# A change to a kernel

A Trainium2 kernel in raw Bass. Each change is traced through the code before it is run; then its result is given, and at the end why.

## The inputs

The reference program's inputs, by name, type and shape:

~~~text
x: float32 [4, 1024, 256]
ctx_768: float32 [4, 77, 192]
mask_BxS2_bk0: bool [4, 77]
L0_xattn_ln_x_g: float32 [192]
L0_xattn_ln_x_b: float32 [192]
L0_xattn_ln_l_g: float32 [256]
L0_xattn_ln_l_b: float32 [256]
L0_xattn_qn_g: float32 [64]
L0_xattn_kn_g: float32 [64]
L0_xattn_Wq: float32 [256, 256]
L0_xattn_Wkv: float32 [512, 192]
L0_xattn_Wlkv: float32 [512, 256]
L0_xattn_Wo: float32 [256, 256]
L0_xattn_bo: float32 [256]
L0_ffn_gate_w: float32 [64, 256]
L0_ffn_gate_bias: float32 [64]
L0_ffn_w_gate: float32 [64, 256, 128]
L0_ffn_w_up: float32 [64, 256, 128]
L0_ffn_w_down: float32 [64, 128, 256]
~~~

## The kernel

This version passes the check below. Parts that the changes do not touch are left out, as marked.

~~~python
from contextlib import ExitStack
import numpy as np
import concourse.bass as bass
from concourse import mybir
F32 = mybir.dt.float32
F32R = mybir.dt.float32r
BF16 = mybir.dt.bfloat16
U32 = mybir.dt.uint32
I32 = mybir.dt.int32
U8 = mybir.dt.uint8
ALU = mybir.AluOpType
ACT = mybir.ActivationFunctionType
AX = mybir.AxisListType
P = 128
B, S, D = 4, 1024, 256
NCTX, DCTX = 77, 192
H, DH = 4, 64
PR = H // 2
TPB = S // P
QT = 4
QW = QT * P
NKT = TPB + 1
NCP = NCTX + 1
NK = S + NCP
VW = DH + 1
VP = 3 * DH
NSC = 3
E, TOPK, G, TG, CAP = 64, 8, 8, 4, 256
EG = E // G
I = 128
ROUTE_SCALE = 2.5
NTOK = B * S
DUMP = CAP
ROW = D + 1 + E
LN_EPS = 1e-5
RMS_EPS = 1e-8
BIG = 1e30
MAGIC = 0x5F3759DF
SIDE = 3
RING = 8
JOIN_PARTS = 8
W_FREE = (16, 22, 39)
W_BUFS = W_FREE[-1]
NPR = 3
KEY_PAIRS = (NKT + 1) // 2
NORMED = {(B - 1, 1): ((0, 2), (2, 4))}
CHOSEN = {}
def key_order(b):
    return (0, 1, 2, 3, 4, 5, 6, 7, TPB) if b == 0 else (4, 5, 6, 7, 0, 1, 2, 3, TPB)
COST = {"z": {"act": 0.6}, "ln_turn": {"pe": 0.25, "act": 0.95}, "qk": {"pe": 1.75, "act": 1.2},
# ... lines 51 to 61 left out
SCORES, VALUES, COPIES = {"pe": 0.95, "act": 1.2}, {"pe": 1.75}, {"act": 2.4}
SLOT = 2.4
STATS_PIECES = 9
CHOICE = ("gates", "group_sums", "groups", "mask_groups", "bar_groups", "best", "replace", "chosen",
          "count", "pos", "slots", "slot_ids", "weights", "scale_weights")
CHOICE_TIME = {"gates": 0.9, "group_sums": 2.2, "groups": 0.85, "mask_groups": 1.4, "bar_groups": 0.45,
               "best": 0.75, "replace": 1.2, "chosen": 0.45, "count": 0.9, "pos": 0.9, "slots": 1.4, "slot_ids": 0.4,
               "weights": 1.2, "scale_weights": 0.65}
ENGINES = ("pe", "act", "dve", "pool", "sp")
UNITS = {"ln_turn": (1, "act"), "qk": (1, "act"), "v": (1, "act"), "q_turn": (1, "act"), "k_turn": (1, "act"),
         "max": (2, "dve"), "max_ctx": (1, "dve"), "qb": (2, "act"), "proj": (1, "dve"), "hn_turn": (1, "act"),
         "logits": (1, "act"), "pos": (1, "dve")}
PATIENCE = 0.3
FILLS = 4
HALF_SCATTERS = 16 * QT * TOPK
PHASE = 2 * NKT * PR
KEY_PACE = 4
ROOM = 1
START = -60
class Plan:
    def __init__(self):
        self.tasks, self.steps, self.blocks = [], [], []
        self.slots, self.load, self.at, self.newest, self.last_scatter = {}, {}, {}, {}, 0
        order = [(b, x, pr) for b in range(B) for x in range(2) for pr in range(PR)]
        n_slots = PHASE * 2 * B
        for g in range(n_slots):
# ... lines 88 to 91 left out
        self.maxima((0, 0, 0), START, -3)
        for n, blk in enumerate(order[1:]):
            self.scales(order[n], 2 * NKT * (n + 1))
        self.put(("residual", 0, 0), 0)
        for b in range(B):
# ... lines 97 to 106 left out
        for g in range(START, 0):
            for t in self.slots.get(g, ()):
                self.add(*t)
        self.add("scores", *order[0], 0)
        for g in range(n_slots):
            n, kt = g // 2, g // 2 % NKT
            if g % 2 == 0 and n + 1 < NKT * len(order):
                self.add("scores", *order[(n + 1) // NKT], (n + 1) % NKT)
            if g % 2:
# ... lines 116 to 124 left out
        rows_made = [self.row_tasks(B - 1, 1, *tiles) for tiles in NORMED[(B - 1, 1)]]
# ... lines 126 to 131 left out
    def fill(self, g, cost):
        for e, c in cost.items():
            at = g
            while c > 0:
                have = self.load.get((e, at), 0.0)
                part = min(c, max(SLOT - have, 0.0))
                self.load[(e, at)] = have + part
                c -= part
                at += 1
    def put(self, t, first, after=(), room=ROOM):
        first = max([first, self.newest.get(t[0], first)] + [self.at[k] + hop for k, hop in after])
        cost = COST[t[0]]
        def over(g):
            return max([0.0] + [self.load.get((e, g), 0.0) + c - SLOT for e, c in cost.items()])
        g = min(range(first, first + room + 1), key=over)
        self.slots.setdefault(g, []).append(t)
        for e, c in cost.items():
            self.load[(e, g)] = self.load.get((e, g), 0.0) + c
        self.at[t] = self.newest[t[0]] = g
        return g
    def chain(self, tasks, first, after=(), pace=0):
        for n, t in enumerate(tasks):
            self.put(t, first + int(pace * n), after)
            after = [(t, 0 if n + 1 < len(tasks) and set(COST[tasks[n + 1][0]]) == set(COST[t[0]]) else 1)]
        return after
    def scales(self, blk, first):
        self.chain([("scale", *blk, q) for q in range(2)], first + 1, pace=2)
    def stats(self, b, first):
        self.put(("x_next", b), first, [(("z", b - 1, TPB), 1)])
        self.chain([("stats", b, n) for n in range(STATS_PIECES)], first, [(("x_next", b), 4)])
    def keys(self, b, first, free, pace):
        begin = max(first, self.at[("stats", b, STATS_PIECES - 1)] + 1 if b else first)
        for pair in range(KEY_PAIRS):
# ... lines 165 to 193 left out
        after = [(("neg", *self.last_blk), 1)] if first > 0 else []
# ... lines 195 to 215 left out
    def add(self, kind, *args):
        if kind == "scores":
            self.steps.append(args)
            if args[3] == 0:
                self.blocks.append(args[:3])
        self.tasks.append((kind, *args))
    def row_tasks(self, b, x, q0, q1):
        out = [("proj", b, x, t) for t in range(q0, q1)]
        out += [("hn_scale", b, x, n, q0, q1) for n in range(4)]
        out += [("hn", b, x, t) for t in range(q0, q1)]
        for t in range(q0, q1):
            out.append(("hn_turn", b, x, t))
            if t > q0:
                out.append(("logits", b, x, t - 1))
        return out + [("logits", b, x, q1 - 1)]
    def route_tasks(self, b, x):
        out = [t for tiles in NORMED.get((b, x), ((0, QT),)) for t in self.row_tasks(b, x, *tiles)]
        last = out.index(("hn", b, x, QT - 1))
        out[last + 1:last + 1] = [("store", b, x), ("residual", b, 1) if x == 0 else ("residual", b + 1, 0)]
        for part in CHOSEN.get((b, x), ((0, QT),)):
            out += [(kind, b, x, *part) for kind in CHOICE]
        return out
    def normed_with(self, b, x, q):
        return next(k for k in NORMED.get((b, x), ((0, QT),)) if k[0] <= q < k[1])
    def needs(self, t):
        kind = t[0]
        def made(b, j, each=NKT, of=1):
            return each * b + key_order(b).index(j) // of
        def tile_at(at):
            return at // NKT, key_order(at // NKT)[at % NKT]
        if kind in ("z", "ln_turn", "qk", "v", "q_turn", "k_turn"):
# ... lines 247 to 316 left out
        elif kind in ("max", "max_ctx"):
# ... lines 318 to 365 left out
        elif kind in CHOICE:
# ... lines 367 to 409 left out
        elif kind == "o_copy":
            n = self.block_no[t[1:]]
            done = [("values", *t[1:], NKT - 1, "pe")]
            if n:
                done += [("scale", *self.blocks[n - 1], q, "dve") for q in range(2)]
                if t[3] == 0:
                    done.append(("proj", *self.blocks[n - 1][:2], QT - 1, "pe"))
            yield "act", 2.4, done
            if t[2:] == (1, 1) or t[1:] == (B - 1, 0, PR - 1):
                yield "sp", 0.3, [("values", *t[1:], NKT - 1, "pe")]
        elif kind == "scale":
            yield "dve", 2.35, [("o_copy", *t[1:4], "act")]
    def normed(self, at):
        b, pair = at // KEY_PAIRS, at % KEY_PAIRS
        return ("norm_q" if pair < KEY_PAIRS - 1 else "norm", b, pair, "pool")
    def schedule(self):
        tasks = self.tasks
        self.block_no = {k: n for n, k in enumerate(self.blocks)}
        self.step_no = {k: n for n, k in enumerate(self.steps)}
        turns = [t for t in tasks if t[0] == "hn_turn"]
        self.rank = {t: n for n, t in enumerate(turns)}
        self.logits = [t for t in tasks if t[0] == "logits"]
        chosen = [t[1:] for t in tasks if t[0] == CHOICE[0]]
# ... lines 433 to 435 left out
        for n, t in enumerate(tasks):
            parts = list(self.needs(t))
            for e, time, done in parts:
                if e == "pe" and t[0] in UNITS:
                    done = done + [(*k, -time) for other, _, need in parts if other == UNITS[t[0]][1] for k in need
                                   if k != (*t, "pe") and type(k[-1]) is str]
                queues[e].setdefault(t[0], []).append((n, t, time, done))
        for e in ENGINES:
            for k in queues[e].values():
                k.reverse()
        end, free = {("stats", 0, STATS_PIECES - 1, "dve"): 16.5}, dict.fromkeys(ENGINES, 0.0)
        self.order = {e: [] for e in ENGINES}
        banks = [None] * SIDE
        filled = 0
        self.units = []
        def ready(e, n, t, time, done):
            at = free[e]
            for k in done:
                late = 0.06
                if type(k[-1]) is float:
                    k, late = k[:-1], k[-1]
                if k not in end:
                    return None
                at = max(at, end[k] + late)
            if e == "pe" and t[0] in UNITS:
                for i in range(UNITS[t[0]][0]):
                    last = banks[(filled + i) % SIDE]
                    if last:
                        if last not in end:
                            return None
                        at = max(at, end[last] + 0.06)
            return at
        best = {}
        while any(queues[e] for e in ENGINES):
            for e in ENGINES:
                if e in best:
                    continue
                can = [(ready(e, *k[-1]), k[-1]) for k in queues[e].values()]
                can = [k for k in can if k[0] is not None]
                if can:
                    soon = min(k[0] for k in can)
                    best[e] = min((k for k in can if k[0] <= soon + PATIENCE), key=lambda k: k[1][0])
            e = min(best, key=lambda k: best[k][0])
            at, (n, t, time, done) = best[e]
            queues[e][t[0]].pop()
            if not queues[e][t[0]]:
                del queues[e][t[0]]
            free[e] = end[(*t, e)] = at + time
            self.order[e].append(t)
            if e == "pe" and t[0] in UNITS:
                count, by = UNITS[t[0]]
                for i in range(count):
                    banks[filled % SIDE] = (*t, by)
                    filled += 1
                self.units += [t] if count == 1 else [(*t, i) for i in range(count)]
            best = {}
        self.end = end
def build(nc, a, out):
    with ExitStack() as ctx:
        def sem(name):
            return ctx.enter_context(nc.semaphore(name))
        slot_rows = nc.dram_tensor("slot_rows", [E * CAP, ROW], F32).ap()
        odd_sum = nc.dram_tensor("odd_sum", [NTOK + DUMP, D], F32).ap()
        names = ["x_loaded", "ctx_loaded", "wqkv_in", "wkvx_in", "qk_g_in", "misc_in", "mask_loaded", "mask_made",
                 "const_made", "empty_made", "pads_made", "filled", "vec_step", "pool_step", "stats_done", "z_made", "unit_full",
                 "emptied_act", "emptied_vec", "squares_summed", "rs_made", "normed", "hi_made", "lo_made", "ql_made",
                 "kb_copied0", "kb_copied1", "neg_made", "scores_full", "probs_made", "values_done",
                 "o_copied", "o_scaled", "xres_loaded", "xres_based", "x2_stored", "hn_scaled", "hn_made", "sel_made",
                 "slots_made", "rows_made", "scattered0", "scattered1",
                 *[f"w_early{n}" for n in range(3)], *[f"w_loaded{n}" for n in range(W_BUFS)],
                 *[f"x_in{n}" for n in range(RING)], "rows_turned", "turned_copied", "gate_up", "silu_made", "h_made",
                 "y_full", "y_made", "added0", "added1", "joined"]
        program(nc, a, out, slot_rows, odd_sum, {n: sem(n) for n in names}, ctx)
def rsqrt(v, link, x, shifted, y, t, pieces=range(4)):
    if 0 in pieces:
        link(v.tensor_scalar(shifted, x.bitcast(U32), 1, None, ALU.logical_shift_right))
        link(v.tensor_scalar(y.bitcast(I32), shifted, -1.0, float(MAGIC), ALU.mult, ALU.add))
    for n in pieces:
        if n > 0:
            link(v.scalar_tensor_tensor(t, y, -0.5, y, ALU.mult, ALU.mult))
            link(v.tensor_tensor(t, t, x, ALU.mult))
            link(v.scalar_tensor_tensor(y, t, 1.5, y, ALU.add, ALU.mult))
def layernorm_stats(v, link, s, m, b, piece):
    eps_v, scale, scale2, half, shifted = (m[n] for n in ("st_v", "ln_s", "st_r", "st_t", "st_i"))
    mean, var = m["mv"][:, :, 0], m["mv"][:, :, 1]
    lat = slice(0, TPB)
    if piece < 3:
        if piece == 0:
            v.wait_ge(s["x_loaded"], 16 * (b + 1))
            v.wait_ge(s["ctx_loaded"], 16 * (b + 1))
        for j in range(3 * piece, 3 * piece + 3):
            src = m["xin"][:, j, :] if j < TPB else m["xctx"][:]
            rj = P if j < TPB else NCTX
            i = v.bn_stats(m["bn"][0:rj, j, :], src)
        link(i)
    elif piece == 3:
        for j in range(NKT):
            rj = P if j < TPB else NCTX
            i = v.bn_aggr(m["mv"][0:rj, j, :], m["bn"][0:rj, j, :])
        link(i)
    elif piece == 4:
        link(v.tensor_scalar(eps_v[:], var, LN_EPS, None, ALU.add))
        rsqrt(v, link, eps_v[:], shifted[:], scale[:], half[:], (0, 1))
    elif piece == 5:
        rsqrt(v, link, eps_v[:], shifted[:], scale[:], half[:], (2, 3))
    elif piece == 6:
        link(v.tensor_tensor(eps_v[:, lat], scale[:, lat], scale[:, lat], ALU.mult))
        link(v.tensor_tensor(eps_v[:, lat], eps_v[:, lat], var[:, lat], ALU.mult))
        link(v.tensor_scalar(eps_v[:, lat], eps_v[:, lat], LN_EPS, None, ALU.add))
        rsqrt(v, link, eps_v[:, lat], shifted[:, lat], scale2[:, lat], half[:, lat], (0,))
    elif piece == 7:
        rsqrt(v, link, eps_v[:, lat], shifted[:, lat], scale2[:, lat], half[:, lat], (1, 2))
    else:
        rsqrt(v, link, eps_v[:, lat], shifted[:, lat], scale2[:, lat], half[:, lat], (3,))
        link(v.tensor_tensor(scale[:, lat], scale[:, lat], scale2[:, lat], ALU.mult))
        v.scalar_tensor_tensor(m["ln_nb"][:], mean, -1.0, scale[:], ALU.mult, ALU.mult).then_inc(s["stats_done"], 1)
def program(nc, a, out, slot_rows, odd_sum, s, ctx):
    def sb(name, shape, dt=F32):
        return ctx.enter_context(nc.sbuf_tensor(name, shape, dt))
    with ExitStack() as first:
        def sb_first(name, shape, dt=F32):
            return first.enter_context(nc.sbuf_tensor(name, shape, dt))
        pool_mem = sb_first("pool", [P, PR * NKT * VP + TPB * D + 4 * 2 * D])
        K = [sb_first("K0", [P, H, NK], F32R), sb_first("K1", [P, H, NK], F32R)]
        Q0, Q1 = sb_first("Q0", [P, H, QW], F32R), [sb_first("Q1a", [P, H, QW], F32R), sb_first("Q1b", [P, H, QW], F32R)]
        QL0 = sb_first("QL0", [P, H, QT, VW], F32R)
# ... lines 562 to 571 left out
        wkvx = sb_first("wkvx_s", [DCTX // 2, 2, 2 * D])
        rows = [sb_first("rows0", [P, QT, ROW]), sb_first("rows1", [P, QT, ROW])]
        reused = (pool_mem, *K, Q0, *Q1, QL0, *QL1, V1, probs, oT, xres, sq, st, Kb, *qbT, wqkv, wkvx, *rows)
        sizes = [int(np.prod(k.shape[1:])) for k in reused]
    (pool_2, K0_2, K1_2, Q0_2, Q1a_2, Q1b_2, QL0_2, QL1a_2, QL1b_2, V1_2, probs_2, oT_2, xres_2, sq_2, st_2,
     Kb_2, qbT0_2, qbT1_2, wqkv_2, wkvx_2, rows0_2, rows1_2) = (
# ... lines 578 to 585 left out
    gam = sb("gam", [P, H, DH])
    ident = sb("ident", [P, P])
    tri = sb("tri", [P, P], BF16)
    ones = sb("ones_b", [P, P], BF16)
# ... lines 590 to 593 left out
    V = [pool_mem[:, 0:x_at].rearrange("p (g t d) -> p g t d", g=PR, t=NKT), V1[:]]
# ... lines 595 to 619 left out
    hi4, lo4 = (rep[:, :, k:k + 32].rearrange("p q (g e) -> p q g e", g=G) for k in (0, 32))
    hi2, lo2, mid2 = (key[:, :, k:k + 16].rearrange("p q (g e) -> p q g e", g=G) for k in (0, 16, 32))
    hi1, lo1, mid1 = (sel[:, :, k:k + 8].rearrange("p q (g e) -> p q g e", g=G) for k in (0, 8, 16))
    gs, pen = (sb(n, [P, QT, G]) for n in ("gs", "pen"))
    gm8, v8, k8, adj = (sb(n, [P, QT, 8]) for n in ("gm8", "v8", "k8", "adj"))
    g4, gr = sb("g4", [P, QT, 8]), sb("gr", [P, QT, 8])
    selb = sb("selb", [P, QT, E], BF16)
    carry = sb("carry", [P, QT + 1, E], BF16)
    wden = sb("wden", [P, QT])
    slot_idx = [sb("slot_idx0", [P, QT, 8], U32), sb("slot_idx1", [P, QT, 8], U32)]
    ps_s = ctx.enter_context(nc.psum_tensor("ps_s", [P, NSC, QW], F32))
    ps_o = ctx.enter_context(nc.psum_tensor("ps_o", [P, 2, QW], F32))
    ps_u = ctx.enter_context(nc.psum_tensor("ps_u", [P, SIDE, 512], F32))
    m = locals()
    def parts(t, count, size):
        return [t[:, size * n:size * (n + 1)] for n in range(count)]
    w_at = parts(pool_2, 8, 3 * D) + parts(K0_2, 5, 3 * D) + parts(Q1a_2, 2, 3 * D) + parts(QL1a_2, 1, 3 * D)
    w_at += parts(Q0_2, 2, 3 * D) + parts(QL0_2, 1, 3 * D) + parts(sq_2, 1, 3 * D) + parts(st_2, 2, 3 * D)
    w_at += parts(K1_2, 5, 3 * D) + parts(Kb_2, 5, 3 * D) + parts(probs_2, 4, 3 * D) + parts(Q1b_2, 2, 3 * D)
# ... lines 639 to 644 left out
    silu, hid = parts(xres_2, 4, CAP)[0:2], parts(xres_2, 4, CAP)[2:4]
    row_ids = sb("row_ids", [P, RING, 2], U32)
    ps_x, ps_g, ps_y = (k.rearrange("p b (t q) -> p b t q", t=2) for k in (ps_s[:, 0:2], ps_u[:, 0:2], ps_o[:, 0:2]))
    slots_dram = slot_rows.rearrange("(e p t) r -> e p t r", p=P, t=2)
    plan = Plan()
    units, steps, blocks = plan.units, plan.steps, plan.blocks
    unit_no = {u: i for i, u in enumerate(units)}
    step_no = {u: i for i, u in enumerate(steps)}
    block_no = {u: i for i, u in enumerate(blocks)}
    logit_units = [u for u in units if u[0] == "logits"]
    turn_units = [u for u in units if u[0] == "hn_turn"]
    pos_units = [u for u in units if u[0] == "pos"]
    scaled_no = {(t[4], *t[1:3]): n for n, t in enumerate(t for t in plan.tasks if t[0] == "hn_scale" and t[3] == 3)}
    part_no = {(*u[1:3], q): n for n, u in enumerate(pos_units) for q in range(u[3], u[4])}
    def owner(u):
        return "vec" if UNITS[u[0]][1] == "dve" else "act"
    emptied = [0] * len(units)
    for e in ("act", "dve"):
        n = 0
        for t in plan.order[e]:
            if t[0] in UNITS and UNITS[t[0]][1] == e:
                for u in [t] if UNITS[t[0]][0] == 1 else [(*t, i) for i in range(2)]:
                    n += 1
                    emptied[unit_no[u]] = n
    def bank(u):
        return ps_u[:, unit_no[u] % SIDE, :]
    def wait_full(eng, u):
        eng.wait_ge(s["unit_full"], unit_no[u] + 1)
    def wait_empty(eng, u):
        eng.wait_ge(s["emptied_" + owner(u)], emptied[unit_no[u]])
    def wait_block(eng, blk):
        eng.wait_ge(s["values_done"], NKT * (block_no[blk] + 1))
    def rows_of(j):
        return P if j < TPB else NCTX
    def queries(b, x):
        return (Q0, QL0) if x == 0 else (Q1[b % 2], QL1[b % 2])
    quarters = st[:].rearrange("p c a (g e) d -> p (c a g) (e d)", e=2).rearrange("p k (f d) -> p k f d", f=4)
    def raw_pairs(at):
        return raw[:, at % 2].rearrange("p c a (g e) d -> p (c a g) e d", e=2)
    def made(b, j, each=NKT, of=1):
        return each * b + key_order(b).index(j) // of
    def of_tiles(pair):
        return slice(0, 4 * PR) if pair < KEY_PAIRS - 1 else slice(2 * PR, 3 * PR)
    def ql_count(at):
        return (KEY_PAIRS - 1) * (at // KEY_PAIRS) + min(at % KEY_PAIRS + 1, KEY_PAIRS - 1)
    def keys_of(pair):
        return slice(2 * PR, of_tiles(pair).stop)
    def norms(r, at, pair):
        flat = r[:, at % 2].rearrange("p c a h -> p (c a h)")
        return flat if pair < KEY_PAIRS - 1 else flat[:, 2 * H:3 * H]
# ... lines 695 to 697 left out
    with ExitStack() as inner, nc.Block() as block:
        inner.enter_context(nc.allow_non_contiguous_dma(reason="small constants"))
        @block.sync
        def _(sp):
            def fill_slots(half):
                mine = slice(half * E // 2, (half + 1) * E // 2)
                sp.dma_start(slot_rows.rearrange("(e p t) r -> p e (t r)", p=P, t=2)[:, mine, :],
                             empty.rearrange("p t r -> p (t r)").unsqueeze(1).to_broadcast([P, E // 2, 2 * ROW])
                             ).then_inc(s["filled"], 16)
            def copy_kb(b, pr):
                for h in range(2 * pr, 2 * pr + 2):
                    high = slice(0, DH) if h % 2 == 0 else slice(DH, 2 * DH)
                    sp.dma_start(Kb[0:DH, h, 0:NK].bitcast(F32), K[b % 2][high, h, :].bitcast(F32)
                                 ).then_inc(s[f"kb_copied{pr}"], 16)
            sp.dma_start(xin, x_dram[0]).then_inc(s["x_loaded"], 16)
            sp.dma_start(xctx[:], a["ctx"][0]).then_inc(s["ctx_loaded"], 16)
            for dst, src in ((ln_g, a["ln_g"]), (ln_b, a["ln_b"]), (wqkv, a["wqkv"])):
                sp.dma_start(dst[:], src).then_inc(s["wqkv_in"], 16)
            sp.dma_start(qk_g[:], a["qk_g"].to_broadcast([P, 2 * DH])).then_inc(s["qk_g_in"], 16)
            for dst, src in ((lx_g, a["lx_g"]), (lx_b, a["lx_b"]), (wkvx, a["wkvx"])):
                sp.dma_start(dst[:], src).then_inc(s["wkvx_in"], 16)
            sp.dma_start(mask_u8[:], a["mask_col"].rearrange("b n o -> n (b o)")).then_inc(s["mask_loaded"], 16)
            sp.dma_start(mask_row8[:], a["mask_row"].rearrange("b o n -> o b n")).then_inc(s["mask_loaded"], 16)
            sp.dma_start(bo[:], a["bo"].to_broadcast([P, D])).then_inc(s["misc_in"], 16)
            sp.dma_start(gate_bias[:], a["gate_bias"].to_broadcast([P, E])).then_inc(s["misc_in"], 16)
            sp.dma_start(wo[:], a["wo"]).then_inc(s["misc_in"], 16)
            sp.dma_start(gate[:], a["gate"]).then_inc(s["misc_in"], 16)
            sp.wait_ge(s["empty_made"], 1)
            fill_slots(0)
            for t in plan.order["sp"]:
                kind = t[0]
                if kind == "kv_done":
                    b = t[1]
                    wait_empty(sp, ("k_turn", b, NKT - 1))
                    if b:
                        wait_block(sp, (b - 1, 1, 0))
                    copy_kb(b, 0)
                    if b == 0:
                        copy_kb(0, 1)
                        fill_slots(1)
                        sp.dma_start(out[NTOK:NTOK + DUMP, :].rearrange("(p t) d -> p t d", t=2),
                                     rows[1][:, 0:2, 0:D]).then_inc(s["filled"], 16)
                        sp.dma_start(odd_sum.rearrange("(p t) d -> p t d", p=P),
                                     rows[1][:, 0:1, 0:D].to_broadcast([P, (NTOK + DUMP) // P, D])
                                     ).then_inc(s["filled"], 16)
                elif kind == "o_copy" and t[2:] == (1, 1):
                    b = t[1]
                    if b + 1 < B:
                        wait_block(sp, t[1:])
                        copy_kb(b + 1, 1)
                    if b == B - 2:
                        sp.wait_ge(s["z_made"], NKT * B)
                        sp.wait_ge(s["lo_made"], KEY_PAIRS * B)
                        sp.wait_ge(s["ql_made"], (KEY_PAIRS - 1) * B)
                        for e in range(W_FREE[0]):
                            sp.dma_start(w_at[e], a["wexp"][e]).then_inc(s["w_early0"], 16)
                elif kind == "o_copy" and t[1:] == (B - 1, 0, PR - 1):
                    wait_block(sp, t[1:])
                    sp.wait_ge(s["squares_summed"], NKT * B)
# ... lines 757 to 769 left out
                elif kind == "x_next":
                    b = t[1]
                    sp.wait_ge(s["z_made"], NKT * b)
                    sp.dma_start(xin, x_dram[b]).then_inc(s["x_loaded"], 16)
                    sp.dma_start(xctx[:], a["ctx"][b]).then_inc(s["ctx_loaded"], 16)
            wait_block(sp, (B - 1, 1, PR - 1))
            for e in range(W_FREE[1], W_FREE[2]):
                sp.dma_start(w_at[e], a["wexp"][e]).then_inc(s["w_early2"], 16)
            def load_rows(e):
                sp.dma_start(xr[e % RING], slots_dram[e]).then_inc(s[f"x_in{e % RING}"], 16)
            for x in range(2):
                sp.wait_ge(s[f"scattered{x}"], B * HALF_SCATTERS)
            sp.wait_ge(s["x2_stored"], 16 * 2 * B)
            for e in range(RING):
                load_rows(e)
            for e in range(RING, E):
                sp.wait_ge(s["y_made"], e - RING + 1)
                load_rows(e)
                later = e - RING + W_BUFS
# ... lines 789 to 791 left out
        def _(pool):
            n_pool = 0
            def link(ins):
                nonlocal n_pool
                n_pool += 1
                ins.then_inc(s["pool_step"], 1)
                pool.wait_ge(s["pool_step"], n_pool)
            link(pool.memset(ident[:], 0.0))
            pool.affine_select(out=ident[:], in_=ident[:], compare_op=ALU.not_equal, fill=1.0, base=0,
                               pattern=[[-1, P]], channel_multiplier=1).then_inc(s["const_made"], 1)
            pool.memset(rows[1][:], 0.0)
            link(pool.memset(empty, 0.0))
            pool.iota(empty[:, :, D:D + 1], pattern=[[P, 2], [0, 1]], base=NTOK, channel_multiplier=1,
                      allow_small_or_imprecise_dtypes=True).then_inc(s["empty_made"], 1)
            pool.wait_ge(s["empty_made"], 1)
# ... lines 807 to 818 left out
            def scatter(b, x, q, k):
                n = part_no[(b, x, q)]
                if k == 0:
                    pool.wait_ge(s["slots_made"], n + 1)
                    pool.wait_ge(s["rows_made"], n + 1)
                    pool.wait_ge(s["hn_made"], QT * (2 * b + x) + q + 1)
                    pool.wait_ge(s["filled"], 16 * FILLS)
                pool.indirect_dma_start(
                    out=slot_rows, out_offset=bass.IndirectOffsetOnAxis(ap=slot_idx[x][:, q, k:k + 1], axis=0),
                    in_=rows[x][:, q, :], in_offset=None, bounds_check=E * CAP - 1,
                    oob_is_err=False).then_inc(s[f"scattered{x}"], 16)
            for t in plan.order["pool"]:
                kind = t[0]
                if kind == "norm":
                    b, pair = t[1:]
                    at = KEY_PAIRS * b + pair
                    rows_ = raw[:, at % 2].rearrange("p c a h d -> p (c a h) d")
                    if pair == KEY_PAIRS - 1:
                        rows_ = rows_[:, 2 * H:3 * H, :]
                    y = norms(rs_y, at, pair)
                    pool.wait_ge(s["rs_made"], at + 1)
                    i = pool.tensor_tensor(rows_, rows_, y.unsqueeze(2).to_broadcast([P, y.shape[1], DH]), ALU.mult)
                    if pair == KEY_PAIRS - 1:
                        i.then_inc(s["normed"], 1)
                    else:
                        link(i)
                elif kind == "norm_q":
# ... lines 846 to 848 left out
                    if at == 0:
                        pool.wait_ge(s["pads_made"], 2)
                    pool.tensor_tensor(mine, mine, gam[:].rearrange("p h d -> p (h d)").unsqueeze(1).to_broadcast(
                        [P, 2, H * DH]), ALU.mult).then_inc(s["normed"], 1)
                elif kind == "lo":
# ... lines 854 to 877 left out
                        pool.wait_ge(s["misc_in"], 16 * 4)
                    pool.wait_ge(s["xres_loaded"], 16 * (2 * b + x + 1))
                    for j in range(QT):
                        pool.tensor_tensor(xres[:, j, :], xres[:, j, :], bo[:], ALU.add
                                           ).then_inc(s["xres_based"], 1)
                elif kind == "scat":
                    scatter(*t[1:])
            for e in range(E):
                pool.wait_ge(s["y_made"], e + 1)
                if e >= 2:
                    pool.wait_ge(s[f"added{e % 2}"], 32 * (e // 2))
                for t in range(2):
                    pool.indirect_dma_start(
                        out=(out, odd_sum)[e % 2],
                        out_offset=bass.IndirectOffsetOnAxis(ap=row_ids[:, e % RING, t:t + 1], axis=0),
                        in_=y_out[e % RING][:, t, :], in_offset=None, bounds_check=NTOK + DUMP - 1, oob_is_err=True,
                        compute_op=ALU.add).then_inc(s[f"added{e % 2}"], 16)
            for parity in range(2):
                pool.wait_ge(s[f"added{parity}"], 16 * E)
            out_v = out[0:NTOK, :].rearrange("(n p t) d -> n p (t d)", p=P, t=NTOK // P // JOIN_PARTS)
            odd_v = odd_sum[0:NTOK, :].rearrange("(n p t) d -> n p (t d)", p=P, t=NTOK // P // JOIN_PARTS)
            for n in range(JOIN_PARTS):
                pool.dma_start(out_v[n], odd_v[n], accum_op=ALU.add, max_dma_last_dim=4096).then_inc(s["joined"], 16)
            pool.wait_ge(s["joined"], 16 * JOIN_PARTS)
        @block.tensor
        def _(pe):
            def free_bank(u):
                if unit_no[u] >= SIDE:
                    wait_empty(pe, units[unit_no[u] - SIDE])
            pe.wait_ge(s["const_made"], 1)
            for t in plan.order["pe"]:
                kind = t[0]
                if t in unit_no:
                    free_bank(t)
                if kind == "ln_turn":
                    b, j = t[1:]
                    w, rj = (P, rows_of(j)) if j < TPB else (DCTX // 2, NCTX)
                    at = made(b, j)
                    pe.wait_ge(s["z_made"], at + 1)
                    for c in range(2):
                        i = pe.transpose(bank(t)[0:w, c * P:c * P + rj], z[0:rj, at % 2, c * w:(c + 1) * w],
                                         ident[0:rj, 0:rj])
                    i.then_inc(s["unit_full"], 1)
                elif kind in ("qk", "v"):
                    b, j = t[1:]
                    rj = rows_of(j)
                    at = made(b, j)
                    wait_empty(pe, ("ln_turn", b, j))
                    w = P if j < TPB else DCTX // 2
                    if b == 0 and kind == "qk" and j in (key_order(b)[0], TPB):
                        pe.wait_ge(s["wqkv_in" if j < TPB else "wkvx_in"], 16 * 3)
                    if kind == "qk":
# ... lines 930 to 939 left out
                elif kind in ("q_turn", "k_turn"):
# ... lines 941 to 947 left out
                    for h in range(H):
                        i = pe.transpose(bank(t)[:, h * P:h * P + rj], st[0:rj, c, key_order(b).index(j) % 2, h, :].bitcast(F32),
                                         ident[0:rj, 0:rj])
                    i.then_inc(s["unit_full"], 1)
                elif kind == "max":
# ... lines 953 to 1031 left out
                elif kind == "hn_turn":
                    b, x, tile = t[1:]
                    pe.wait_ge(s["hn_made"], QT * (2 * b + x) + tile + 1)
                    for c in range(2):
                        i = pe.transpose(bank(t)[:, c * P:(c + 1) * P], rows[x][:, tile, c * P:(c + 1) * P], ident[:])
                    i.then_inc(s["unit_full"], 1)
                elif kind == "logits":
# ... lines 1039 to 1048 left out
                    pe.wait_ge(s["sel_made"], n + 1)
                    first, end = t[3:]
                    for tile in range(first, end):
                        dst = bank(t)[:, tile * E:(tile + 1) * E]
                        pe.matmul(dst, tri[:], selb[:, tile, :], start=(tile == first), stop=False,
                                  skip_group_check=True)
                        i = pe.matmul(dst, ones[:], carry[:, tile, :], start=False, stop=(tile == end - 1),
                                      skip_group_check=True)
                    i.then_inc(s["unit_full"], 1)
            def turn(e):
                pe.wait_ge(s[f"x_in{e % RING}"], 16 * (e // RING + 1))
                if e >= 2:
                    pe.wait_ge(s["turned_copied"], e - 1)
                for k in range(2):
                    for t in range(2):
                        i = pe.transpose(ps_x[:, e % 2, k, t * P:(t + 1) * P], xr[e % RING][:, t, k * P:(k + 1) * P],
                                         ident[:])
                i.then_inc(s["rows_turned"], 1)
            def gate_up(e):
# ... lines 1068 to 1081 left out
            def down(e):
                pe.wait_ge(s["h_made"], e + 1)
                if e >= 2:
                    pe.wait_ge(s["y_made"], e - 1)
                for t in range(2):
                    i = pe.matmul(ps_y[:, e % 2, t, :], hid[e % 2][:, t * P:(t + 1) * P],
                                  w_at[e % W_BUFS][:, 4 * I:4 * I + D], start=True, stop=True)
                i.then_inc(s["y_full"], 1)
            turn(0)
            turn(1)
# ... lines 1092 to 1099 left out
        def _(act):
            for t in plan.order["act"]:
# ... lines 1102 to 1104 left out
                if kind == "z":
# ... lines 1106 to 1110 left out
                    if at >= 2:
                        wait_full(act, [u for u in units if u[0] == "ln_turn"][at - 2])
                    src = xin[:, j, :] if j < TPB else xctx[:]
                    act.activation(z[0:rj, at % 2, 0:w], src, ACT.Identity, scale=ln_s[0:rj, j:j + 1],
# ... lines 1115 to 1218 left out
                elif kind == "hn":
# ... lines 1220 to 1222 left out
                    if tile == 0:
                        if b == 0:
                            act.wait_ge(s["filled"], 16 * FILLS)
                        else:
                            act.wait_ge(s[f"scattered{x}"], HALF_SCATTERS * b)
                    act.activation(rows[x][:, tile, 0:D], xres[:, tile, :], ACT.Identity,
                                   scale=c_y[:, tile:tile + 1], bias=c_nb[:, tile:tile + 1]).then_inc(s["hn_made"], 1)
                elif kind == "hn_turn":
# ... lines 1231 to 1235 left out
                elif kind == "logits":
                    b, x, tile = t[1:]
                    if tile == 0 and 2 * b + x:
                        act.wait_ge(s["sel_made"], part_no[(b, 0, QT - 1) if x else (b - 1, 1, QT - 1)] + 1)
                    act.activation(th[:, tile, :], bank(t)[:, 0:E], ACT.Tanh, scale=0.5
                                   ).then_inc(s["emptied_act"], 1)
            def copy(e):
                act.wait_ge(s["rows_turned"], e + 1)
                if e >= 2:
                    act.wait_ge(s["gate_up"], e - 1)
                act.activation(xT[e % 2], ps_x[:, e % 2, :, :], ACT.Copy).then_inc(s["turned_copied"], 1)
            def gate_of(e):
                act.wait_ge(s["gate_up"], e + 1)
                if e >= 2:
                    act.wait_ge(s["h_made"], e - 1)
                act.activation(silu[e % 2], ps_g[:, e % 2, 0, :], ACT.Silu).then_inc(s["silu_made"], 1)
            copy(0)
            copy(1)
            gate_of(0)
            for e in range(1, E):
                if e < E - 1:
                    copy(e + 1)
                gate_of(e)
        @block.vector
        def _(v):
            n_vec = 0
            def link(ins):
                nonlocal n_vec
                n_vec += 1
                ins.then_inc(s["vec_step"], 1)
                v.wait_ge(s["vec_step"], n_vec)
            v.memset(one_row[:].bitcast(F32), 1.0)
            v.memset(carry[:], 0.0)
            v.memset(g4[:], 3e38)
            v.memset(mv[:], 1.0)
            link(v.memset(mask_row[:].bitcast(F32), -BIG))
            for piece in range(STATS_PIECES):
                layernorm_stats(v, link, s, m, 0, piece)
            v.wait_ge(s["qk_g_in"], 16)
            for h in range(H):
                i = v.scalar_tensor_tensor(gam[:, h, :], qk_g[:, 0:DH], DH ** -0.5, qk_g[:, DH:2 * DH], ALU.mult,
                                           ALU.mult)
            i.then_inc(s["pads_made"], 1)
            v.wait_ge(s["mask_loaded"], 32)
            v.tensor_scalar(mask_bias[:], mask_u8[:], BIG, -BIG, ALU.mult, ALU.add)
            v.tensor_scalar(mask_row[:, :, 0:NCTX], mask_row8[:], BIG, -BIG, ALU.mult, ALU.add
                            ).then_inc(s["mask_made"], 1)
            n_part = 0
            for t in plan.order["dve"]:
                kind = t[0]
                if kind in ("max_ctx", "proj", "pos"):
# ... lines 1287 to 1425 left out
                elif kind == "slot_ids":
                    if b and tiles.start == 0:
                        v.wait_ge(s[f"scattered{x}"], HALF_SCATTERS * b)
                    link(v.tensor_scalar(adj[:, tiles, :], k8[:, tiles, :], 0.0, 1e6, ALU.is_equal, ALU.mult))
                    v.scalar_tensor_tensor(slot_idx[x][:, tiles, :], k8[:, tiles, :], -1.0, adj[:, tiles, :], ALU.add,
                                           ALU.add).then_inc(s["slots_made"], 1)
                elif kind == "weights":
                    link(v.tensor_tensor(wsel_, sc_, selb[:, tiles, :], ALU.mult))
# ... lines 1434 to 1436 left out
                elif kind == "scale_weights":
                    link(v.scalar_tensor_tensor(rows[x][:, tiles, D + 1:ROW], wsel_, ROUTE_SCALE,
                                                wden_.unsqueeze(2).to_broadcast([P, n_tiles, E]), ALU.mult, ALU.mult))
                    ids = slice(QT * x + tiles.start, QT * x + tiles.stop)
                    v.tensor_copy(rows[x][:, tiles, D:D + 1], token_id[:, ids].unsqueeze(2)).then_inc(s["rows_made"], 1)
                    if x == 1 and tiles.stop == QT:
                        v.wait_ge(s["rows_made"], n_part)
                        link(v.tensor_scalar(token_id[:], token_id[:], float(S), None, ALU.add))
            def hidden(e):
                v.wait_ge(s["silu_made"], e + 1)
                if e >= 2:
                    v.wait_ge(s["y_full"], e - 1)
                v.tensor_tensor(hid[e % 2], silu[e % 2], ps_g[:, e % 2, 1, :], ALU.mult).then_inc(s["h_made"], 1)
            def weigh(e):
                r = e % RING
                v.wait_ge(s["y_full"], e + 1)
                if e >= RING:
                    v.wait_ge(s[f"added{e % 2}"], 32 * ((e - RING) // 2 + 1))
                for t in range(2):
                    v.tensor_scalar(y_out[r][:, t, :], ps_y[:, e % 2, t, :], xr[r][:, t, D + 1 + e:D + 2 + e], None, ALU.mult)
                v.tensor_copy(row_ids[:, r, :].unsqueeze(2), xr[r][:, :, D:D + 1]).then_inc(s["y_made"], 1)
            hidden(0)
            for e in range(1, E):
                hidden(e)
                weigh(e - 1)
            weigh(E - 1)
def kernel(x, ctx_768, mask_BxS2_bk0, L0_xattn_ln_x_g, L0_xattn_ln_x_b, L0_xattn_ln_l_g, L0_xattn_ln_l_b,
# ... lines 1464 to 1466 left out
    from concourse.bass_utils import run_bass_kernel_spmd
    def chunks(wt, rows):
        return wt.reshape(-1, rows, wt.shape[-1]).transpose(1, 0, 2)
    arr = np.asarray
    mask = arr(mask_BxS2_bk0)
    wg = arr(L0_ffn_w_gate).reshape(E, 2, P, I).transpose(0, 2, 1, 3).reshape(E, P, 2 * I)
    wu = arr(L0_ffn_w_up).reshape(E, 2, P, I).transpose(0, 2, 1, 3).reshape(E, P, 2 * I)
    data = {
        "x": arr(x).reshape(NTOK, D),
        "ctx": arr(ctx_768),
        "mask_col": mask.reshape(B, NCTX, 1),
        "mask_row": mask.reshape(B, 1, NCTX),
# ... lines 1479 to 1493 left out
    for name, value in data.items():
        arrays[f"in_{name}"] = np.ascontiguousarray(value)
        aps[name] = nc.dram_tensor(f"in_{name}", value.shape, mybir.dt.from_np(value.dtype),
                                   kind="ExternalInput").ap()
    out = nc.dram_tensor("out_rows", (NTOK + DUMP, D), F32, kind="ExternalOutput").ap()
# ... lines 1499 to 1502 left out
~~~

## The check

Each version is built for the chip and then run in the instruction-level simulator with its race detector on. The run must end, and the outputs must be finite and agree with the reference within bounds. A version can fail by a data race, a semaphore race, a deadlock, NaN or inf, wrong values, a read of memory that it has not written, or a refusal by the build. The simulator fills memory that was never written with NaN and refuses most reads of bytes that still belong to an earlier tile. The race detector takes semaphore waits and drains, with what follows from them, as order. Queue order serves between TensorE's matmuls and transposes, except in the row-tile case below; on another engine it does not order a compute instruction's write after an earlier compute instruction's read, whatever the distance. It also counts as data races, when nothing orders them, two engines on one PSUM bank and 32-partition quadrant, reads included; two matmuls from different row tiles of one tiling mode into one bank and quadrant; and two Pool instructions in which different Q7 cores both read or both write the same 16 partitions, the cores being counted from each operand's start partition. A wait on an engine's compute instruction covers its earlier compute instructions. Most reads of SBUF or PSUM bytes last written under another tensor's name are refused, padding included.

## Change 1, to the kernel above

~~~diff
--- before.py
+++ after.py
@@ -38,6 +38,7 @@
 MAGIC = 0x5F3759DF
 SIDE = 3
 RING = 8
+PLANES = 3
 JOIN_PARTS = 8
 W_FREE = (16, 22, 39)
 W_BUFS = W_FREE[-1]
@@ -72,7 +73,9 @@
          "max": (2, "dve"), "max_ctx": (1, "dve"), "qb": (2, "act"), "proj": (1, "dve"), "hn_turn": (1, "act"),
          "logits": (1, "act"), "pos": (1, "dve")}
 PATIENCE = 0.3
-FILLS = 4
+IDLE, FILLED, TURN = 0.7, 0.8, 0.11
+FILLS = 5
+LAST, IDLE_LAST = 4, 80
 HALF_SCATTERS = 16 * QT * TOPK
 PHASE = 2 * NKT * PR
 KEY_PACE = 4
@@ -446,7 +449,7 @@
         end, free = {("stats", 0, STATS_PIECES - 1, "dve"): 16.5}, dict.fromkeys(ENGINES, 0.0)
         self.order = {e: [] for e in ENGINES}
         banks = [None] * SIDE
-        filled = 0
+        filled = scored = valued = 0
         self.units = []
         def ready(e, n, t, time, done):
             at = free[e]
@@ -480,6 +483,10 @@
             queues[e][t[0]].pop()
             if not queues[e][t[0]]:
                 del queues[e][t[0]]
+            if e == "pe" and at - free[e] > IDLE and (not scored or valued == len(self.steps)):
+                self.order[e].append(("idle", int(FILLED * (at - max(free[e], 2.0)) / TURN)))
+            scored += t[0] == "scores" and e == "pe"
+            valued += t[0] == "values" and e == "pe"
             free[e] = end[(*t, e)] = at + time
             self.order[e].append(t)
             if e == "pe" and t[0] in UNITS:
@@ -495,17 +502,17 @@
         def sem(name):
             return ctx.enter_context(nc.semaphore(name))
         slot_rows = nc.dram_tensor("slot_rows", [E * CAP, ROW], F32).ap()
-        odd_sum = nc.dram_tensor("odd_sum", [NTOK + DUMP, D], F32).ap()
+        sums = [nc.dram_tensor(f"sum{n}", [NTOK + DUMP, D], F32).ap() for n in range(1, PLANES)]
         names = ["x_loaded", "ctx_loaded", "wqkv_in", "wkvx_in", "qk_g_in", "misc_in", "mask_loaded", "mask_made",
                  "const_made", "empty_made", "pads_made", "filled", "vec_step", "pool_step", "stats_done", "z_made", "unit_full",
                  "emptied_act", "emptied_vec", "squares_summed", "rs_made", "normed", "hi_made", "lo_made", "ql_made",
                  "kb_copied0", "kb_copied1", "neg_made", "scores_full", "probs_made", "values_done",
                  "o_copied", "o_scaled", "xres_loaded", "xres_based", "x2_stored", "hn_scaled", "hn_made", "sel_made",
-                 "slots_made", "rows_made", "scattered0", "scattered1",
+                 "slots_made", "rows_made", "scattered0", "scattered1", "scatters_end",
                  *[f"w_early{n}" for n in range(3)], *[f"w_loaded{n}" for n in range(W_BUFS)],
                  *[f"x_in{n}" for n in range(RING)], "rows_turned", "turned_copied", "gate_up", "silu_made", "h_made",
-                 "y_full", "y_made", "added0", "added1", "joined"]
-        program(nc, a, out, slot_rows, odd_sum, {n: sem(n) for n in names}, ctx)
+                 "y_full", "y_made", *[f"added{n}" for n in range(PLANES)], *[f"joined{n}" for n in range(JOIN_PARTS)]]
+        program(nc, a, out, slot_rows, sums, {n: sem(n) for n in names}, ctx)
 def rsqrt(v, link, x, shifted, y, t, pieces=range(4)):
     if 0 in pieces:
         link(v.tensor_scalar(shifted, x.bitcast(U32), 1, None, ALU.logical_shift_right))
@@ -549,7 +556,7 @@
         rsqrt(v, link, eps_v[:, lat], shifted[:, lat], scale2[:, lat], half[:, lat], (3,))
         link(v.tensor_tensor(scale[:, lat], scale[:, lat], scale2[:, lat], ALU.mult))
         v.scalar_tensor_tensor(m["ln_nb"][:], mean, -1.0, scale[:], ALU.mult, ALU.mult).then_inc(s["stats_done"], 1)
-def program(nc, a, out, slot_rows, odd_sum, s, ctx):
+def program(nc, a, out, slot_rows, sums, s, ctx):
     def sb(name, shape, dt=F32):
         return ctx.enter_context(nc.sbuf_tensor(name, shape, dt))
     with ExitStack() as first:
@@ -626,6 +633,7 @@
     selb = sb("selb", [P, QT, E], BF16)
     carry = sb("carry", [P, QT + 1, E], BF16)
     wden = sb("wden", [P, QT])
+    silu_first = sb("silu_first", [P, 1])
     slot_idx = [sb("slot_idx0", [P, QT, 8], U32), sb("slot_idx1", [P, QT, 8], U32)]
     ps_s = ctx.enter_context(nc.psum_tensor("ps_s", [P, NSC, QW], F32))
     ps_o = ctx.enter_context(nc.psum_tensor("ps_o", [P, 2, QW], F32))
@@ -737,9 +745,10 @@
                         fill_slots(1)
                         sp.dma_start(out[NTOK:NTOK + DUMP, :].rearrange("(p t) d -> p t d", t=2),
                                      rows[1][:, 0:2, 0:D]).then_inc(s["filled"], 16)
-                        sp.dma_start(odd_sum.rearrange("(p t) d -> p t d", p=P),
-                                     rows[1][:, 0:1, 0:D].to_broadcast([P, (NTOK + DUMP) // P, D])
-                                     ).then_inc(s["filled"], 16)
+                        for plane in sums:
+                            sp.dma_start(plane.rearrange("(p t) d -> p t d", p=P),
+                                         rows[1][:, 0:1, 0:D].to_broadcast([P, (NTOK + DUMP) // P, D])
+                                         ).then_inc(s["filled"], 16)
                 elif kind == "o_copy" and t[2:] == (1, 1):
                     b = t[1]
                     if b + 1 < B:
@@ -827,6 +836,8 @@
                     out=slot_rows, out_offset=bass.IndirectOffsetOnAxis(ap=slot_idx[x][:, q, k:k + 1], axis=0),
                     in_=rows[x][:, q, :], in_offset=None, bounds_check=E * CAP - 1,
                     oob_is_err=False).then_inc(s[f"scattered{x}"], 16)
+                if (b, x, q, k) == (B - 1, 1, QT - 1, TOPK - 1 - LAST):
+                    pool.sem_inc(s["scatters_end"], 1)
             for t in plan.order["pool"]:
                 kind = t[0]
                 if kind == "norm":
@@ -884,32 +895,42 @@
                     scatter(*t[1:])
             for e in range(E):
                 pool.wait_ge(s["y_made"], e + 1)
-                if e >= 2:
-                    pool.wait_ge(s[f"added{e % 2}"], 32 * (e // 2))
+                if e >= PLANES:
+                    pool.wait_ge(s[f"added{e % PLANES}"], 32 * (e // PLANES))
                 for t in range(2):
                     pool.indirect_dma_start(
-                        out=(out, odd_sum)[e % 2],
+                        out=(out, *sums)[e % PLANES],
                         out_offset=bass.IndirectOffsetOnAxis(ap=row_ids[:, e % RING, t:t + 1], axis=0),
                         in_=y_out[e % RING][:, t, :], in_offset=None, bounds_check=NTOK + DUMP - 1, oob_is_err=True,
-                        compute_op=ALU.add).then_inc(s[f"added{e % 2}"], 16)
-            for parity in range(2):
-                pool.wait_ge(s[f"added{parity}"], 16 * E)
-            out_v = out[0:NTOK, :].rearrange("(n p t) d -> n p (t d)", p=P, t=NTOK // P // JOIN_PARTS)
-            odd_v = odd_sum[0:NTOK, :].rearrange("(n p t) d -> n p (t d)", p=P, t=NTOK // P // JOIN_PARTS)
+                        compute_op=ALU.add).then_inc(s[f"added{e % PLANES}"], 16)
+            for n in range(PLANES):
+                pool.wait_ge(s[f"added{n}"], 32 * len(range(n, E, PLANES)))
+            out_v, *sum_v = (k[0:NTOK, :].rearrange("(n p t) d -> n p (t d)", p=P, t=NTOK // P // JOIN_PARTS)
+                             for k in (out, *sums))
+            for plane in range(1, PLANES):
+                for n in range(JOIN_PARTS):
+                    if plane > 1:
+                        pool.wait_ge(s[f"joined{n}"], 16 * (plane - 1))
+                    pool.dma_start(out_v[n], sum_v[plane - 1][n], accum_op=ALU.add, max_dma_last_dim=4096
+                                   ).then_inc(s[f"joined{n}"], 16)
             for n in range(JOIN_PARTS):
-                pool.dma_start(out_v[n], odd_v[n], accum_op=ALU.add, max_dma_last_dim=4096).then_inc(s["joined"], 16)
-            pool.wait_ge(s["joined"], 16 * JOIN_PARTS)
+                pool.wait_ge(s[f"joined{n}"], 16 * (PLANES - 1))
         @block.tensor
         def _(pe):
             def free_bank(u):
                 if unit_no[u] >= SIDE:
                     wait_empty(pe, units[unit_no[u] - SIDE])
+            def idle(turns):
+                for n in range(turns):
+                    pe.transpose(ps_s[:, 2, 0:P], ident[:], ident[:])
             pe.wait_ge(s["const_made"], 1)
             for t in plan.order["pe"]:
                 kind = t[0]
                 if t in unit_no:
                     free_bank(t)
-                if kind == "ln_turn":
+                if kind == "idle":
+                    idle(t[1])
+                elif kind == "ln_turn":
                     b, j = t[1:]
                     w, rj = (P, rows_of(j)) if j < TPB else (DCTX // 2, NCTX)
                     at = made(b, j)
@@ -1055,6 +1076,8 @@
                         i = pe.matmul(dst, ones[:], carry[:, tile, :], start=False, stop=(tile == end - 1),
                                       skip_group_check=True)
                     i.then_inc(s["unit_full"], 1)
+            pe.wait_ge(s["scatters_end"], 1)
+            idle(IDLE_LAST)
             def turn(e):
                 pe.wait_ge(s[f"x_in{e % RING}"], 16 * (e // RING + 1))
                 if e >= 2:
@@ -1249,6 +1272,7 @@
                 if e >= 2:
                     act.wait_ge(s["h_made"], e - 1)
                 act.activation(silu[e % 2], ps_g[:, e % 2, 0, :], ACT.Silu).then_inc(s["silu_made"], 1)
+            act.activation(silu_first[:], silu_first[:], ACT.Silu)
             copy(0)
             copy(1)
             gate_of(0)
@@ -1268,6 +1292,7 @@
             v.memset(carry[:], 0.0)
             v.memset(g4[:], 3e38)
             v.memset(mv[:], 1.0)
+            v.memset(silu_first[:], 0.0)
             link(v.memset(mask_row[:].bitcast(F32), -BIG))
             for piece in range(STATS_PIECES):
                 layernorm_stats(v, link, s, m, 0, piece)
@@ -1451,7 +1476,7 @@
                 r = e % RING
                 v.wait_ge(s["y_full"], e + 1)
                 if e >= RING:
-                    v.wait_ge(s[f"added{e % 2}"], 32 * ((e - RING) // 2 + 1))
+                    v.wait_ge(s[f"added{(e - RING) % PLANES}"], 32 * ((e - RING) // PLANES + 1))
                 for t in range(2):
                     v.tensor_scalar(y_out[r][:, t, :], ps_y[:, e % 2, t, :], xr[r][:, t, D + 1 + e:D + 2 + e], None, ALU.mult)
                 v.tensor_copy(row_ids[:, r, :].unsqueeze(2), xr[r][:, :, D:D + 1]).then_inc(s["y_made"], 1)
~~~

### Trace

1. Hunks in order.
 - `PLANES = 3`; `IDLE, FILLED, TURN`, `FILLS` 4 to 5, `LAST, IDLE_LAST = 4, 80`.
 - Scheduler: counters `scored` and `valued`, and `("idle", n)` entries in `self.order["pe"]`.
 - `build`/`program`: `odd_sum` becomes a list `sums` of two DRAM planes; new semaphores `scatters_end`, `added2`, `joined0..7`.
 - New SBUF tensor `silu_first` [P, 1].
 - sync: zero fill of each plane, on `filled`.
 - pool: `pool.sem_inc(s["scatters_end"], 1)` after one scatter; expert adds modulo 3; final join in two passes.
 - tensor: `idle()` transposes into `ps_s[:, 2, 0:P]`; wait on `scatters_end`, then 80 turns.
 - scalar: an early Silu on `silu_first`. vector: its memset; `weigh` waits on `added{(e - RING) % PLANES}`.

2. Fill count. On `filled` the DMAs are `fill_slots(0)`, `fill_slots(1)`, the `out` dump rows, and two planes: 5. Both printed waits are `16 * FILLS` = 80, the full total, so no subset of DMAs can satisfy them. The new source is again `rows[1][:, 0:1, 0:D]`. Pool zeroes `rows[1]` before the linked memset and the iota that raises `empty_made`, and sync waits `empty_made`. ACT's first write into those columns at b = 0 is `hn`, tile 0, behind `filled` >= 80. DVE writes only columns D and up there. Each plane has 4352 rows, 34 per partition, matching the broadcast. The extra fill closes.

3. Are the planes zero before the first accumulate? Pool waits `filled` at 80 in every `scatter` with k == 0, long before the expert loop in its own program. Plane 0 is `out`: `store` must land first. Sync waits `x2_stored` at 128 before `load_rows`, and `x_in`, turns, `h_made`, `y_full`, `y_made` follow. Pool waits `y_made`, so the chain reaches it.

4. Adds on one plane. e = 0, 1, 2 use planes 0, 1, 2 with no wait. e = 3 waits `added0` >= 32*(3//3) = 32, both DMAs of expert 0. e = 31 is plane 1 and waits 32*10 = 320; experts 1, 4, ..., 28 are ten. e = 63 is plane 0 and waits 32*21 = 672; experts 0..60 on that plane are 21. So at most one expert's pair is in flight per plane. The Trainium skill's DMA page warns that accumulates touching the same bytes lose additions. Can the two t DMAs of one expert meet? One expert holds a token once, and empty slots carry ids NTOK + p + 128*t, distinct over both t. Rows are disjoint, and different planes are different tensors. Order holds.

5. `weigh` reuse of `y_out` and `row_ids`. e = 8 must follow expert 0: `added0` >= 32*(0//3+1) = 32. e = 9 waits `added1` >= 32; e = 11 follows expert 3 with `added0` >= 64. e = 40 follows expert 32: plane 2, 32*(10+1) = 352; experts 2, 5, ..., 32 are eleven. e = 63 follows 55: plane 1, 32*19 = 608; 1..55 are 19. Can a later expert on the plane supply increments to these waits early? Pool issues expert e+3 only after the previous pair reached its full count, so each value has one meaning. Circularity: `weigh(8)` needs expert 0 added, which needs only `y_made` >= 1. No cycle.

6. End of adds and join. The waits are 32*len(range(n, 64, 3)): 22, 21 and 21 experts, so 704, 672, 672, the totals issued. Then plane 1 adds 8 pieces of [128, 4*256] into `out_v[n]`, each on its own `joined{n}`. Plane 2 waits `joined{n}` >= 16 before adding to the same piece. The end waits 32 each. Pieces are disjoint; two accumulates into one piece are separated by a full count. One semaphore per piece avoids mixing of increments.

7. `idle` and PSUM. It writes ps_s bank 2; who else uses it? Scores rotate over three `ps_s` banks; `ps_x` is `ps_s[:, 0:2]`, `ps_g` is in `ps_u`, `ps_y` in `ps_o`. An idle entry needs `not scored` or `valued == len(self.steps)`. Before any score nothing has been written in ps_s for another engine to read. Scores follow the ln/qk units, whose PE waits on emptied units (`wait_empty(pe, ("ln_turn", b, j))`) cover PE instructions before them, idle transposes included. So even a row-tile difference at the first scores does not leave a pair unordered.

8. The second window. One `values` task per step mirrors one `scores` task per step (block, kt). `valued` is updated after the check, so the first possible entry follows the last `values` on the PE. Is ACT still reading bank 2 for exponentials? Values consume probabilities; their PE body is left out, but `values_done` work can only run after `probs_made` of that step. The last probs read therefore precedes the idle. Bank 2 is unused for the rest of the kernel, so the 80 last turns meet nobody.

9. Idle details. First gap: PE is free at 0 and stats end at 16.5, so n is about 0.8*15/0.11, near 110 turns. If `at` lies below 2.0 the count is negative and `range` is empty. `("idle", n)` is not in `unit_no`, so no bank is claimed and `unit_full` is not raised. Operands: F32 `ident` both ways into an F32 PSUM slice, as `hn_turn` has with F32 rows. `const_made` is waited ahead of the loop, so `ident` is written. Transposes to the same columns follow each other on TensorE, whose queue order serves.

10. `scatters_end`. The condition is (3, 1, 3, 8-1-4 = 3); k runs 0..7 and `HALF_SCATTERS` counts 8 per tile, so it fires once. PE waits 1. Can Pool be waiting for PE there? Pool needs `slots_made`, `rows_made`, `hn_made` of that tile, all served by PE work earlier in its program, before the new wait. The increment guards no data, so issue-time firing does no harm. The builder's `sem_inc` on Pool is not otherwise used in printed lines; whether it exists cannot be read off, though the call has an ordinary form.

11. `silu_first`. DVE memsets it, then links a later memset, so `stats_done` covers it. ACT's `z` needs `ln_s` and `ln_nb` from those statistics; the wait line is left out, but those operands demand it, and many DVE handoffs follow before the new Silu. ACT reads zeros and writes silu(0) = 0 in place; no other engine touches it. Form matches `gate_of`. Cost is 4 bytes per partition plus any padding; the total cannot be formed.

12. Semaphore total: 44 plain names (with `scatters_end`), 3 + 39 + 8 for weights and rows, 7 expert names, 3 `added`, 8 `joined`: 112, below the 256 the Trainium skill's overview gives. No printed use of `odd_sum` or old `joined` survives.

13. Weighing: no step left a fault. The riskiest new access is the idle transpose into ps_s bank 2; `valued == len(self.steps)` and `not scored` keep it away from live scores. Second is the modulo-3 reuse, closed by `32 * ((e - RING) // PLANES + 1)`. What remains is unseen builder behaviour for `sem_inc` and space. The forecast is a pass.

Verdict before the run: it passes the check (chance of passing: 87 in 100).

### Result

The version passed the check. It also gave the right result on a Trainium2 chip.

## Why change 1 passed

A near version failed with a semaphore race:

~~~text
SemaphoreRace: PE (I-6388) waits for semaphore $142 scattered1 >= 1984, which can be met by Pool (I-1365) (incremented it to 1552), Pool (I-1368) (incremented it to 1568), Pool (I-1371) (incremented it to 1584), Pool (I-1374) (incremented it to 1600), Pool (I-1377) (incremented it to 1616), Pool (I-1380) (incremented it to 1632), Pool (I-1383) (incremented it to 1648), Pool (I-1386) (incremented it to 1664), Pool (I-1393) (incremented it to 1680), Pool (I-1396) (incremented it to 1696), Pool (I-1399) (incremented it to 1712), Pool (I-1402) (incremented it to 1728), Pool (I-1405) (incremented it to 1744), Pool (I-1408) (incremented it to 1760), Pool (I-1411) (incremented it to 1776), Pool (I- [cut]
~~~

From that version to this one:

~~~diff
--- before.py
+++ after.py
@@ -509,5 +509,5 @@
                  "kb_copied0", "kb_copied1", "neg_made", "scores_full", "probs_made", "values_done",
                  "o_copied", "o_scaled", "xres_loaded", "xres_based", "x2_stored", "hn_scaled", "hn_made", "sel_made",
-                 "slots_made", "rows_made", "scattered0", "scattered1",
+                 "slots_made", "rows_made", "scattered0", "scattered1", "scatters_end",
                  *[f"w_early{n}" for n in range(3)], *[f"w_loaded{n}" for n in range(W_BUFS)],
                  *[f"x_in{n}" for n in range(RING)], "rows_turned", "turned_copied", "gate_up", "silu_made", "h_made",
@@ -634,4 +634,5 @@
     carry = sb("carry", [P, QT + 1, E], BF16)
     wden = sb("wden", [P, QT])
+    silu_first = sb("silu_first", [P, 1])
     slot_idx = [sb("slot_idx0", [P, QT, 8], U32), sb("slot_idx1", [P, QT, 8], U32)]
     ps_s = ctx.enter_context(nc.psum_tensor("ps_s", [P, NSC, QW], F32))
@@ -836,4 +837,6 @@
                     in_=rows[x][:, q, :], in_offset=None, bounds_check=E * CAP - 1,
                     oob_is_err=False).then_inc(s[f"scattered{x}"], 16)
+                if (b, x, q, k) == (B - 1, 1, QT - 1, TOPK - 1 - LAST):
+                    pool.sem_inc(s["scatters_end"], 1)
             for t in plan.order["pool"]:
                 kind = t[0]
@@ -1074,5 +1077,5 @@
                                       skip_group_check=True)
                     i.then_inc(s["unit_full"], 1)
-            pe.wait_ge(s["scattered1"], B * HALF_SCATTERS - 16 * LAST)
+            pe.wait_ge(s["scatters_end"], 1)
             idle(IDLE_LAST)
             def turn(e):
@@ -1270,4 +1273,5 @@
                     act.wait_ge(s["h_made"], e - 1)
                 act.activation(silu[e % 2], ps_g[:, e % 2, 0, :], ACT.Silu).then_inc(s["silu_made"], 1)
+            act.activation(silu_first[:], silu_first[:], ACT.Silu)
             copy(0)
             copy(1)
@@ -1289,4 +1293,5 @@
             v.memset(g4[:], 3e38)
             v.memset(mv[:], 1.0)
+            v.memset(silu_first[:], 0.0)
             link(v.memset(mask_row[:].bitcast(F32), -BIG))
             for piece in range(STATS_PIECES):
~~~

The easiest place to break was the new hold on PE before `idle(IDLE_LAST)`. `scattered1` counts DMA completions of 16 each. The near version waited for `B * HALF_SCATTERS - 16 * LAST` = 2048 - 64 = 1984. The last half, (b, x) = (3, 1), starts from 3 * 512 = 1536 and issues 32 scatters. Its listed increments begin at 1552, the first of them, and run on until the message is cut.

The Trainium skill's DMA page says that DMAs need not complete in the order of their issue and that two in flight must not share a semaphore with a partial wait. So 1984 may be met by the four last scatters in place of four earlier ones. The message, cut before its end, lists increments by which the wait "can be met".

The passing version waits for `s["scatters_end"]` >= 1, raised once by `pool.sem_inc(s["scatters_end"], 1)` at (3, 1, 3, 3). One increment, one wait, so only one event can meet it. It may fire before that scatter lands, but the idle transposes read only `ident`, so they depend on no scatter.

The other printed `scattered` waits stand at whole halves: `B * HALF_SCATTERS` is the full total, and `HALF_SCATTERS * b` precedes the next half, whose scatters need `slots_made` and `hn_made`.

The trace in hindsight. Step 7 claims too much. `not scored` is tested before `scored` is raised, so an idle entry can stand directly before the first scores, after the waits on emptied units that the step names; those waits do not cover it, and there only queue order or a left-out wait serves. Step 10 decided it: the condition matches one scatter, the wait is for 1, and the increment guards no data. It did not say why the existing `scattered1` count could not serve, which is what the near version's run shows. Step 13 ranked the idle transposes into `ps_s` bank 2 as riskiest. Recounted and right: 5 fills, 704, 672 and 672 in the joins, 112 semaphores.

Steps 7 and 8 rested on left-out score, value and probability lines, and step 11 on the left-out `z` wait. The result settles these in the simulator, and the existence of `sem_inc` and the fit in memory. The version also gave the right result on a chip; no chip run of the near version is shown.

To carry over. When a change makes an engine wait part-way through a batch of DMAs sharing one semaphore, check whether later DMAs of the batch can supply the count; a wait for issue progress that guards no data can use its own semaphore with one increment.
